# A change to a kernel

A Trainium2 kernel in raw Bass. Each change is traced through the code before it is run; then its result is given, and at the end why.

## The inputs

The reference program's inputs, by name, type and shape:

~~~text
x: float32 [15625, 64]
src: int32 [250000]
dst: int32 [250000]
edge_weight: float32 [250000]
L1_gnn_W_self1: float32 [64, 64]
L1_gnn_W_neigh1: float32 [64, 64]
L1_gnn_b1: float32 [64]
L1_gnn_W_self2: float32 [64, 64]
L1_gnn_W_neigh2: float32 [64, 64]
L1_gnn_b2: float32 [64]
~~~

## The kernel

This version passes the check below. Parts that the changes do not touch are left out, as marked.

~~~python
from contextlib import ExitStack
import numpy as np
import concourse.bass as bass
from concourse import mybir
F32 = mybir.dt.float32
I32 = mybir.dt.int32
U16 = mybir.dt.uint16
BF16 = mybir.dt.bfloat16
ALU = mybir.AluOpType
ACT = mybir.ActivationFunctionType
AX = mybir.AxisListType
P = 128
N, D, E = 15625, 64, 250000
LIGHT, SAGE = 3, 2
LAYERS = LIGHT + SAGE
EPS = 1e-5
SB = 2
BN = SB * P
NB = -(-N // BN)
G = NB * SB
WHOLE = N // P
NPAD = G * P
ROWS = -(-E // P)
FULL = E // P
LAST = E - FULL * P
CH = 16
BODY = 2 * CH
ITEMS = -(-(ROWS + NB - 1) // BODY) * BODY
RCH = -(-ROWS // CH)
SETS = -(-ITEMS // P)
SLOTS = SETS * P
RING = P
SEMS = 2 * CH
HOTS = 8
LOOKAHEAD = 4
BANKS = 4
COUNT_P, COUNT_F = 125, E // 125
DVE_COUNTS = 33
BUFS = 4
NOWHERE = 1 << 20
DB = 4
STEPS = G // DB
Q = 4
PART = [0, 32, 64, 96, G]
assert RCH % 2 == 1 and STEPS % 2 == 1 and ROWS % SEMS == 2 and RING >= NB + 4 * CH
XNODES = 3
TOTAL = 2
def build_program(nc, x, src, dst, edge_weight, w_self1, w_neigh1, b1, w_self2, w_neigh2, b2, out):
    table = [x] + [nc.dram_tensor(f"table{l}", (NPAD, D), F32, kind="Internal").ap() for l in range(1, LAYERS)]
    table_p = [None] + [t.rearrange("(p g) d -> p g d", p=P) for t in table[1:]]
    edges = nc.dram_tensor("edges", (SLOTS, 2 * P), I32, kind="Internal").ap()
    edges_a = edges.rearrange("r (a e) -> r a e", a=2)
    ctx = ExitStack()
    with ctx:
        def sb(name, shape, dt=F32):
            return ctx.enter_context(nc.sbuf_tensor(name, shape, dt))
        def ps(name, shape, dt=F32):
            return ctx.enter_context(nc.psum_tensor(name, shape, dt))
        def sem(name):
            return ctx.enter_context(nc.semaphore(name))
        nodes = sb("nodes", [P, 4, G, D])
        degree = sb("degree", [P, G])
# ... lines 63 to 65 left out
        index = sb("index", [P, 2, CH], I32)
        edge_c = sb("edge_c", [P, 2, CH, 2])
        msg = sb("msg", [P, RING, D + 1])
        hot = sb("hot", [P, HOTS, BN])
        ident = sb("ident", [P, P])
        ones = sb("ones", [P, P])
# ... lines 72 to 74 left out
        count = sb("count", [P, NB + 1])
# ... lines 76 to 89 left out
        block_i = sb("block_i", [P, NB], I32)
# ... lines 91 to 102 left out
        sum_f = sb("sum_f", [P, G])
# ... lines 104 to 112 left out
        dst_i = room[0:COUNT_P, 0:COUNT_F].bitcast(I32)
        dst_f = room[0:COUNT_P, COUNT_F:2 * COUNT_F]
        at = 2 * COUNT_F
        below = room[0:COUNT_P, at:at + COUNT_F // 2].bitcast(BF16)
        signs = room[0:COUNT_P, at + COUNT_F // 2:at + COUNT_F].bitcast(BF16)
        at += COUNT_F
        tail = room[0:SLOTS - FULL, at:at + 2 * P].bitcast(I32).rearrange("p (a e) -> p a e", a=2)
        at += 2 * P
        src_x = room[:, at:at + SLOTS // 2].bitcast(U16)
        begun, slips = (room[:, n * SETS * (NB - 1):(n + 1) * SETS * (NB - 1)].rearrange("p (k b) -> p k b", k=SETS)
                        for n in range(2))
        src_rows, low, high = (nodes[:, 0, :, :].rearrange("p g d -> p (g d)")[:, n * SLOTS:(n + 1) * SLOTS].bitcast(I32)
                               for n in range(3))
        src_f = nodes[:, XNODES, :, :].rearrange("p g d -> p (g d)")[:, 0:SLOTS]
        iota_p = ps("iota_p", [P, BN])
        sums = [ps(f"sums{i}", [P, 512]) for i in range(BANKS)]
        stage = [ps(f"stage{i}", [P, 512]) for i in range(3)]
        x_in, dst_in, par_in, tail_in, edges_out, src_in = (
            sem(n) for n in ("x_in", "dst_in", "par_in", "tail_in", "edges_out", "src_in"))
        pads_set, tail_set, iota_set, item_set, ident_set = (
            sem(n) for n in ("pads_set", "tail_set", "iota_set", "item_set", "ident_set"))
        dve_chain = sem("dve_chain")
        src_split, src_done, src_T, src_tab = (sem(n) for n in ("src_split", "src_done", "src_T", "src_tab"))
        starts_set, signed = sem("starts_set"), sem("signed")
        counted, edge_sum, rows_set, regs_ready, regs_T, regs_copied, regs_in = (
            sem(n) for n in ("counted", "edge_sum", "rows_set", "regs_ready", "regs_T", "regs_copied", "regs_in"))
        picked, row_done, row_T = sem("picked"), sem("row_done"), sem("row_T")
        rows_in = [sem(f"rows_in{h}") for h in range(BUFS)]
        tab_done = sem("tab_done")
        total_set = sem("total_set")
        cleared = sem("cleared")
        layer_in = sem("layer_in")
        idx_ready = sem("idx_ready")
        landed = [sem(f"landed{j}") for j in range(SEMS)]
        rows_landed = sem("rows_landed")
        cols_in = sem("cols_in")
        hot_ready = sem("hot_ready")
# ... lines 150 to 152 left out
        paced = sem("paced")
        centred, squared, var_set, std_set, normed = (sem(n) for n in ("centred", "squared", "var_set", "std_set", "normed"))
        mean_ready, node_ready, catT_ready = sem("mean_ready"), sem("node_ready"), sem("catT_ready")
        cat_T = sem("cat_T")
        dense_done, dense_out = sem("dense_done"), sem("dense_out")
        out_done = sem("out_done")
        block = ctx.enter_context(nc.Block())
        def steps(eng, body):
            with eng.Fori(0, STEPS // 2) as two:
                body(two * 2, 0)
                body(two * 2 + 1, 1)
            body(STEPS - 1, 0)
        @block.sync
        def _(sp):
            rows_k = src[0:(SETS - 1) * P * P].rearrange("(k p e) -> p k e", p=P, e=P)
            into = src_rows.rearrange("p (k e) -> p k e", k=SETS)
            sp.dma_start(into[:, 0:SETS - 1, :], rows_k).then_inc(src_in, 16)
            sp.wait_ge(pads_set, 1)
            r0 = (SETS - 1) * P
            sp.dma_start(into[0:FULL - r0, SETS - 1, :], src[r0 * P:FULL * P].rearrange("(r e) -> r e", e=P)).then_inc(src_in, 16)
            sp.dma_start(into[FULL - r0:FULL - r0 + 1, SETS - 1, 0:LAST],
                         src[FULL * P:E].rearrange("(r e) -> r e", r=1)).then_inc(src_in, 16)
            sp.dma_start(dst_i, dst.rearrange("(p f) -> p f", p=COUNT_P)).then_inc(dst_in, 16)
            lists = (dst, edge_weight.bitcast(I32))
            for a, arr in enumerate(lists):
                sp.dma_start(edges_a[0:FULL, a, :], arr[0:FULL * P].rearrange("(r e) -> r e", e=P)).then_inc(edges_out, 16)
            sp.wait_ge(tail_set, 2)
            for a, arr in enumerate(lists):
                sp.dma_start(tail[0:1, a, 0:LAST], arr[FULL * P:E].rearrange("(r e) -> r e", r=1)).then_inc(tail_in, 16)
            sp.wait_ge(tail_in, 32)
            sp.dma_start(edges_a[FULL:SLOTS, :, :], tail).then_inc(edges_out, 16)
            sp.wait_ge(src_T, SETS // 4)
            sp.wait_ge(pads_set, 2)
            sp.dma_start(nodes[:, XNODES, 0:WHOLE, :], x[0:WHOLE * P, :].rearrange("(g p) d -> p g d", p=P)).then_inc(x_in, 16)
            sp.dma_start(nodes[0:N - WHOLE * P, XNODES, WHOLE, :], x[WHOLE * P:N, :]).then_inc(x_in, 16)
            for l, (ws, wn, b) in enumerate(((w_self1, w_neigh1, b1), (w_self2, w_neigh2, b2))):
                sp.dma_start(weights[0:D, l, :], ws).then_inc(par_in, 16)
                sp.dma_start(weights[D:2 * D, l, :], wn).then_inc(par_in, 16)
                for g in range(DB):
                    sp.dma_start(bias[:, l, g, :], b.rearrange("(r d) -> r d", r=1)).then_inc(par_in, 16)
            def relay(layer):
                def row(j, use):
                    sp.wait_ge(landed[j], use * 16)
                    sp.sem_inc(rows_landed, 1)
                uses = [len(range(j, ROWS, SEMS)) for j in range(SEMS)]
                with sp.Fori(0, ROWS // SEMS) as turn:
                    for j in range(SEMS):
                        row(j, turn + (layer * uses[j] + 1))
                for j in range(ROWS % SEMS):
                    row(j, (layer + 1) * uses[j])
            for l in range(LAYERS):
                relay(l)
                for q in range(Q):
                    if l == LIGHT - 1:
                        sp.wait_ge(normed, q + 1)
                        sp.dma_start(table_p[LIGHT][:, PART[q]:PART[q + 1], :],
                                     nodes[:, TOTAL, PART[q]:PART[q + 1], :]).then_inc(layer_in, 16)
                    if l == LIGHT:
                        sp.wait_ge(dense_out, 2 + PART[q + 1] // DB)
                        sp.dma_start(table_p[LIGHT + 1][:, PART[q]:PART[q + 1], :],
                                     nodes[:, XNODES, PART[q]:PART[q + 1], :]).then_inc(layer_in, 16)
                    if l == LIGHT + 1:
                        sp.wait_ge(normed, Q + q + 1)
                        g0, g1 = PART[q], min(PART[q + 1], WHOLE)
                        sp.dma_start(out[g0 * P:g1 * P, :].rearrange("(g p) d -> p g d", p=P),
                                     nodes[:, TOTAL, g0:g1, :]).then_inc(out_done, 16)
            sp.dma_start(out[WHOLE * P:N, :], nodes[0:N - WHOLE * P, TOTAL, WHOLE, :]).then_inc(out_done, 16)
            sp.wait_ge(out_done, 16 * (Q + 1))
            sp.wait_ge(layer_in, 16 * Q * (LAYERS - 1))
        @block.gpsimd
        def _(pool):
            pool.memset(src_rows[:, (SETS - 1) * P:SLOTS], 0).then_inc(pads_set, 1)
            for a, fill in enumerate((NOWHERE, 0)):
                pool.memset(tail[:, a, :], fill).then_inc(tail_set, 1)
            pool.memset(nodes[:, XNODES, WHOLE:G, :], 0.0).then_inc(pads_set, 1)
            pool.iota(iota_i, [[1, BN]], base=0, channel_multiplier=0).then_inc(iota_set, 1)
            pool.memset(ident[:, :], 0.0).then_inc(ident_set, 1)
            pool.wait_ge(ident_set, 1)
            pool.affine_select(out=ident[:, :], in_=ident[:, :], compare_op=ALU.not_equal, fill=1.0, base=0,
                               pattern=[[-1, P]], channel_multiplier=1).then_inc(ident_set, 1)
            pool.iota(block_i[:, :], [[BN, NB]], base=0, channel_multiplier=0).then_inc(item_set, 1)
            pool.iota(item_i[:, :], [[P, SETS]], base=0, channel_multiplier=1).then_inc(item_set, 1)
            def gather_chunk(layer, c, q, first):
                pool.wait_ge(idx_ready, c + (layer * RCH + 1))
                if not first:
                    pool.wait_ge(items_done, c * CH + (layer * ITEMS + CH - RING + NB + HOTS))
                    pool.sem_inc(paced, 1)
                for j in range(CH if not isinstance(c, int) else min(CH, ROWS - c * CH)):
                    pool.indirect_dma_start(msg[:, q * CH + j, 0:D], None, table[layer],
                                            bass.IndirectOffsetOnAxis(index[:, q % 2, j:j + 1], axis=0)
                                            ).then_inc(landed[q % 2 * CH + j], 16)
            per = RING // CH
            for l in range(LAYERS):
                if l:
                    pool.wait_ge(layer_in, l * Q * 16)
                for q in range(per):
                    gather_chunk(l, q, q, True)
                if l == 0:
                    pool.wait_ge(edges_out, 48)
                    pool.wait_ge(rows_set, 1)
                    with pool.Fori(0, SETS // BUFS) as some:
                        for h in range(BUFS):
                            pool.wait_ge(tab_done, some * BUFS + (h + 1))
                            pool.tensor_copy(pick[:, h:h + 1], row_of[:, bass.ds(some * BUFS + h, 1)]).then_inc(picked, 1)
                            pool.wait_ge(picked, some * BUFS + (h + 1))
                            pool.sem_inc(paced, 1)
                            pool.indirect_dma_start(rows[:, h, :, :].rearrange("p a e -> p (a e)"), None, edges,
                                                    bass.IndirectOffsetOnAxis(pick[:, h:h + 1], axis=0)).then_inc(rows_in[h], 16)
                with pool.Fori(1, RCH // per) as turn:
                    for q in range(per):
                        gather_chunk(l, turn * per + q, q, False)
                for c in range(RCH // per * per, RCH):
                    gather_chunk(l, c, c % per, False)
                if l >= LIGHT:
                    src_of = TOTAL if l == LIGHT else XNODES
                    def copy(n, h):
                        pool.wait_ge(cat_T, n + ((l - LIGHT) * STEPS + 1))
                        pool.tensor_copy(both[:, h, :, 0:D], nodes[:, src_of, bass.ds(n * DB, DB), :]).then_inc(node_ready, 1)
                    steps(pool, copy)
        @block.tensor
        def _(pe):
            pe.wait_ge(ident_set, 2)
            for four in range(2 * SETS // 4):
                if four % (SETS // 4) == 0:
                    pe.wait_ge(src_done, 1 + four // (SETS // 4))
                rows_f = src_f if four < SETS // 4 else high.bitcast(F32)
                if four >= 2:
                    pe.wait_ge(src_tab, four - 1)
                for k in range(4):
                    c = (four % (SETS // 4) * 4 + k) * P
                    tr = nc.tensor.transpose(stage[four % 2][:, k * P:(k + 1) * P], rows_f[:, c:c + P], ident[:, :])
                tr.then_inc(src_T, 1)
            pe.wait_ge(counted, 2)
            nc.tensor.matmul(stage[2][:, 0:NB + 1], ones[:, :], count[:, :], start=True, stop=True).then_inc(edge_sum, 1)
            pe.wait_ge(regs_ready, 1)
            nc.tensor.transpose(stage[2][0:3 * SETS, 0:P], regs_f[:, :, :].rearrange("p a k -> p (a k)"), ident[:, :]).then_inc(regs_T, 1)
            with pe.Fori(0, SETS // BUFS) as some:
                for h in range(BUFS):
                    pe.wait_ge(row_done, some * BUFS + (h + 1))
                    pe.wait_ge(tab_done, some * BUFS + (h + 1))
                    nc.tensor.transpose(sums[h][:, 0:P], rowf[:, h, :], ident[:, :])
                    nc.tensor.transpose(sums[h][:, P:2 * P], rows[:, h, 1, :].bitcast(F32), ident[:, :]).then_inc(row_T, 1)
            pe.wait_ge(regs_in, 48)
            flat = msg[:, :, :].rearrange("p r d -> p (r d)")
            def slots(at):
                return nc.values_load_multi_w_load_instructions(
                    item_regs[1:2, bass.ds(at, CH)], engines=[mybir.EngineType.PE], min_val=0, max_val=(RING - 1) * (D + 1),
                    skip_runtime_bounds_check_because="a slot is a row's low bits")[1]
            def rows_needed(at):
                return nc.values_load_multi_w_load_instructions(
                    item_regs[2:3, bass.ds(at + 3, CH // 4, 4)], engines=[mybir.EngineType.PE], min_val=1, max_val=ROWS)[1]
            def sum_layer(layer, width):
                with pe.Fori(0, ITEMS // BODY) as turn:
                    i = turn * BODY + layer * ITEMS
                    for h in range(2):
                        at = slots(turn * BODY + h * CH)
                        need = rows_needed(turn * BODY + h * CH)
                        for jj in range(CH):
                            j = h * CH + jj
                            if j % 4 == 0:
                                pe.wait_ge(rows_landed, need[jj // 4] + layer * ROWS)
                            if j % 2 == 0:
                                pe.wait_ge(bank_free, i + (j + 2))
                                pe.wait_ge(hot_ready, i + (j + 2))
                            for g in range(SB):
                                mm = nc.tensor.matmul(sums[j % BANKS][:, g * width:(g + 1) * width],
# ... lines 319 to 321 left out
            def dense(l):
                def turn_over(n, h):
                    t = n + l * STEPS
                    pe.wait_ge(mean_ready, t + 1)
                    pe.wait_ge(node_ready, t + 1)
                    pe.wait_ge(catT_ready, t + 1)
                    for g in range(DB):
                        tr = nc.tensor.transpose(stage[h][:, g * P:(g + 1) * P], both[:, h, g, :], ident[:, :])
                    tr.then_inc(cat_T, 1)
                def product(n, h):
                    t = n + l * STEPS
                    pe.wait_ge(catT_ready, t + 3)
                    pe.wait_ge(dense_out, t + 1)
                    nc.tensor.matmul(sums[h][:, 0:DB * D], ones[0:1, :], bias[:, l, :, :].rearrange("p g d -> p (g d)"),
                                     start=True, stop=False)
# ... lines 337 to 353 left out
            sum_layer(LIGHT, D + 1)
            pe.wait_ge(par_in, 16 * 2 * (2 + DB))
            dense(0)
            sum_layer(LIGHT + 1, D)
            dense(1)
        @block.scalar
        def _(act):
            def node_row(n):
                return nodes[:, n, :, :].rearrange("p g d -> p (g d)")
            def clear(n):
                nc.scalar.activation(node_row(n), zero[:, 0:1].to_broadcast([P, G * D]), ACT.Copy).then_inc(cleared, 1)
            def src_columns(n):
                to = (src_x if n < SETS // 4 else src_t[:, :])
                c = n % (SETS // 4) * 512
                act.wait_ge(src_T, n + 1)
                nc.scalar.activation(to[:, c:c + 512], stage[n % 2][:, :], ACT.Copy).then_inc(src_tab, 1)
            def index_chunk(layer, c, h):
                act.wait_ge(rows_landed, c * CH + (layer * ROWS - CH + 1))
                nc.scalar.activation(index[:, h, :], (src_t[:, :] if layer else src_x)[:, bass.ds(c * CH, CH)],
                                     ACT.Copy).then_inc(idx_ready, 1)
            def index_chunks(layer, c0, c1):
                with act.Fori(c0 // 2, c1 // 2) as two:
                    index_chunk(layer, two * 2 + 1, 1)
                    index_chunk(layer, two * 2 + 2, 0)
            for n in range(SETS // 4):
                src_columns(n)
            act.wait_ge(src_tab, SETS // 4)
            nc.scalar.activation(index[:, 0, :], src_x[:, 0:CH], ACT.Copy).then_inc(idx_ready, 1)
            for n in range(SETS // 4, 2 * SETS // 4):
                src_columns(n)
            act.wait_ge(starts_set, 2)
            early = RING // CH
            for b in range(DVE_COUNTS, NB):
                c = (b - DVE_COUNTS) // 4 + 1
                if (b - DVE_COUNTS) % 4 == 0 and c < early:
                    index_chunk(0, c, c % 2)
                if b > DVE_COUNTS:
                    act.wait_ge(signed, b - DVE_COUNTS)
                nc.scalar.activation(signs, dst_f, ACT.Sign, bias=starts[0:COUNT_P, b:b + 1], scale=-1.0,
                                     accum_out=below_act[0:COUNT_P, b:b + 1]).then_inc(signed, 1)
            act.wait_ge(x_in, 32)
            nc.scalar.activation(node_row(TOTAL), node_row(XNODES), ACT.Copy, scale=float(LIGHT + 2)).then_inc(total_set, 1)
            clear(0)
            for c in range(min(len(range(DVE_COUNTS, NB, 4)) + 1, early), early + 1):
                index_chunk(0, c, c % 2)
            act.wait_ge(regs_T, 1)
            nc.scalar.activation(regs_i, stage[2][0:3 * SETS, 0:P], ACT.Copy).then_inc(regs_copied, 1)
            act.wait_ge(regs_copied, 1)
            for n in range(3):
                act.dma_start(item_regs[n:n + 1, :].rearrange("r (k p) -> r k p", k=SETS),
                              regs_i[n * SETS:(n + 1) * SETS, :]).then_inc(regs_in, 16)
            with act.Fori(0, SETS // BUFS) as some:
                for h in range(BUFS):
                    act.wait_ge(row_T, some * BUFS + (h + 1))
                    nc.scalar.activation(edge_t[:, bass.ds((some * BUFS + h) * P, P), :].rearrange("p c a -> p a c"),
                                         sums[h][:, 0:2 * P].rearrange("p (a c) -> p a c", a=2), ACT.Copy).then_inc(tab_done, 1)
            def norm(n, squares, scale):
                for q in range(Q):
                    gs = slice(PART[q], PART[q + 1])
                    act.wait_ge(centred, n * Q + q + 1)
                    nc.scalar.activation(nodes[:, squares, gs, :], nodes[:, TOTAL, gs, :], ACT.Square).then_inc(squared, 1)
                for q in range(Q):
                    gs = slice(PART[q], PART[q + 1])
                    act.wait_ge(var_set, n * Q + q + 1)
                    nc.scalar.activation(rstd[:, gs], rstd[:, gs], ACT.Sqrt, scale=scale).then_inc(std_set, 1)
            def dense(l, to, func):
                def columns(n, h):
                    t = n + l * STEPS
                    act.wait_ge(cat_T, t + 3)
                    nc.scalar.activation(bothT[:, h, :], stage[h][:, :], ACT.Copy).then_inc(catT_ready, 1)
                def result(n, h):
                    act.wait_ge(dense_done, n + (l * STEPS + 1))
                    nc.scalar.activation(nodes[:, to, bass.ds(n * DB, DB), :],
                                         sums[h][:, 0:DB * D].rearrange("p (g d) -> p g d", g=DB), func).then_inc(dense_out, 1)
                columns(0, 0)
                with act.Fori(0, STEPS // 2) as two:
                    columns(two * 2 + 1, 1)
                    result(two * 2, 0)
                    columns(two * 2 + 2, 0)
                    result(two * 2 + 1, 1)
                result(STEPS - 1, 0)
            for l in range(LAYERS):
                if l:
                    act.wait_ge(rows_landed, l * ROWS)
                    nc.scalar.activation(index[:, 0, :], src_t[:, 0:CH], ACT.Copy).then_inc(idx_ready, 1)
                index_chunks(l, 0 if l else early, RCH)
                if l == 0:
                    act.wait_ge(tab_done, BUFS + SETS)
                    act.wait_ge(idx_ready, RCH)
                    clear(1)
                if l in (1, 2):
                    act.wait_ge(summed, l)
                    clear(l - 1)
                if l < LIGHT - 1:
                    for q in range(Q):
# ... lines 449 to 463 left out
        def _(dve):
            chained = [0]
            def link(ins):
                chained[0] += 1
                ins.then_inc(dve_chain, 1)
                dve.wait_ge(dve_chain, chained[0])
            nc.vector.memset(ones[:, :], 1.0)
# ... lines 471 to 473 left out
            nc.vector.memset(item_at[:, 0:1], 0.0)
            nc.vector.memset(msg[:, :, D:D + 1], 1.0)
            link(nc.vector.memset(count[:, :], 0.0))
            link(nc.vector.memset(count[0:COUNT_P, NB:NB + 1], float(COUNT_F)))
            dve.sem_inc(items_done, HOTS)
            dve.sem_inc(bank_free, BANKS)
            dve.sem_inc(tab_done, BUFS)
            for ready in (cat_T, catT_ready, dense_out):
                dve.sem_inc(ready, 2)
            dve.wait_ge(src_in, 48)
            nc.vector.tensor_copy(src_f, src_rows).then_inc(src_done, 1)
            dve.wait_ge(dst_in, 16)
            dve.wait_ge(item_set, 1)
            nc.vector.tensor_scalar(starts[:, :], block_i[:, :], -0.5, None, ALU.add).then_inc(starts_set, 1)
            link(nc.vector.tensor_copy(dst_f, dst_i))
            dve.sem_inc(starts_set, 1)
            nc.vector.tensor_scalar(low, src_rows, P - 1, None, ALU.bitwise_and).then_inc(src_split, 1)
            nc.vector.tensor_scalar(high, src_rows, 7, None, ALU.arith_shift_right).then_inc(src_split, 1)
            dve.wait_ge(src_split, 2)
            nc.vector.scalar_tensor_tensor(high.bitcast(F32), low, float(G), high, ALU.mult, ALU.add).then_inc(src_done, 1)
            for b in range(1, DVE_COUNTS):
                link(nc.vector.tensor_scalar(below, dst_f, float(BN * b), None, ALU.is_lt, ALU.add,
                                             accum_out=count[0:COUNT_P, b:b + 1]))
            dve.sem_inc(counted, 1)
            dve.wait_ge(iota_set, 1)
            nc.vector.tensor_copy(iota_p[:, :], iota_i)
            dve.wait_ge(signed, NB - DVE_COUNTS)
            nc.vector.tensor_scalar(count[0:COUNT_P, DVE_COUNTS:NB], below_act[0:COUNT_P, DVE_COUNTS:NB], 0.5, COUNT_F / 2,
                                    ALU.mult, ALU.add).then_inc(counted, 1)
            dve.wait_ge(edge_sum, 1)
            link(nc.vector.tensor_copy(edge_at[:, :], stage[2][:, 0:NB + 1]))
# ... lines 505 to 517 left out
            link(nc.vector.tensor_tensor(slip[:, :], lag[:, 1:NB], lag[:, 0:NB - 1], ALU.subtract))
            dve.wait_ge(item_set, 2)
            link(nc.vector.tensor_copy(item_f[:, :], item_i[:, :]))
            wide = [P, SETS, NB - 1]
# ... lines 522 to 534 left out
            link(nc.vector.tensor_scalar(held_i[:, :], held_i[:, :], RING - 1, None, ALU.bitwise_and))
            nc.vector.tensor_scalar(regs_f[:, 1, :], held_i[:, :], float(D + 1), None, ALU.mult).then_inc(regs_ready, 1)
            with dve.Fori(0, SETS // BUFS) as some:
                for h in range(BUFS):
                    dve.wait_ge(rows_in[h], some * 16 + 16)
                    dve.wait_ge(tab_done, some * BUFS + (h + 1))
                    nc.vector.tensor_scalar(rowf[:, h, :], rows[:, h, 0, :], first_dst[:, bass.ds(some * BUFS + h, 1)], None,
                                            ALU.subtract).then_inc(row_done, 1)
            dve.wait_ge(tab_done, BUFS + SETS)
            dve.wait_ge(regs_in, 48)
            dve.wait_ge(total_set, 1)
            def columns(layer, at, chunk, h):
                nc.vector.tensor_copy(edge_c[:, h, :, :], edge_t[:, bass.ds(at, CH), :]).then_inc(cols_in, 1)
                dve.wait_ge(cols_in, chunk + (layer * (ITEMS // CH) + 1))
            def one_hot(j):
                c = edge_c[:, j // CH % 2, j % CH, :]
                nc.vector.tensor_scalar(hot[:, j % HOTS, :], iota_p[:, :], c[:, 0:1], c[:, 1:2],
                                        ALU.is_equal, ALU.mult).then_inc(hot_ready, 1)
            def add_layer(layer, to, degrees):
                width = D + 1 if degrees else D
                def body(turn, last):
                    i = turn * BODY + layer * ITEMS
                    for h in range(2):
                        groups = nc.values_load_multi_w_load_instructions(
                            item_regs[0:1, bass.ds(turn * BODY + h * CH, CH)], engines=[mybir.EngineType.DVE],
                            min_val=0, max_val=G - SB,
                            skip_runtime_bounds_check_because="a block's first group is below G by construction")[1]
                        for jj in range(CH):
                            j = h * CH + jj
                            ahead = j + LOOKAHEAD
                            if not (last and ahead >= BODY):
                                if ahead % CH == 0:
                                    columns(layer, turn * BODY + ahead, turn * 2 + ahead // CH, ahead // CH % 2)
                                if j % 2 == 0:
                                    dve.wait_ge(items_done, i + (ahead + 2))
                                one_hot(ahead)
                            if j % 2 == 0:
                                dve.wait_ge(items_done, i + (HOTS + j + 2))
                            dve.wait_ge(bank_free, i + (BANKS + j))
                            got = sums[j % BANKS][:, 0:SB * width].rearrange("p (g d) -> p g d", g=SB)
                            if degrees:
                                d = degree[:, bass.ds(groups[jj], SB)]
                                nc.vector.tensor_tensor(d, d, got[:, :, D], ALU.add).then_inc(deg_added, 1)
                            s = (nodes[:, to, bass.ds(groups[jj], SB), :] if isinstance(to, int) else
                                 nodes[:, bass.ds(to, 1), bass.ds(groups[jj], SB), :].rearrange("p l g d -> p (l g) d"))
                            nc.vector.tensor_tensor(s, s, got[:, :, 0:D], ALU.add).then_inc(bank_free, 1)
                columns(layer, 0, 0, 0)
                for k in range(LOOKAHEAD):
# ... lines 583 to 587 left out
            with dve.Fori(0, LIGHT - 1) as l:
                dve.wait_ge(cleared, l + 1)
                add_layer(l, l, False)
                nc.vector.tensor_tensor(nodes[:, TOTAL, :, :], nodes[:, TOTAL, :, :],
                                        nodes[:, bass.ds(l, 1), :, :].rearrange("p l g d -> p (l g) d"), ALU.add).then_inc(summed, 1)
                dve.wait_ge(summed, l + 1)
            add_layer(LIGHT - 1, TOTAL, False)
            def norm(n):
                def wide(v, q):
                    return v.unsqueeze(2).to_broadcast([P, PART[q + 1] - PART[q], D])
                for q in range(Q):
                    gs = slice(PART[q], PART[q + 1])
                    if n == 1:
                        dve.wait_ge(dense_out, 2 + STEPS + PART[q + 1] // DB)
                    link(nc.vector.tensor_reduce(sum_f[:, gs], nodes[:, TOTAL, gs, :], AX.X, ALU.add))
                    link(nc.vector.tensor_scalar(stage[2][:, gs], sum_f[:, gs], 1.0 / D, None, ALU.mult))
                    nc.vector.tensor_tensor(nodes[:, TOTAL, gs, :], nodes[:, TOTAL, gs, :], wide(stage[2][:, gs], q),
                                            ALU.subtract).then_inc(centred, 1)
                for q in range(Q):
                    gs = slice(PART[q], PART[q + 1])
                    dve.wait_ge(squared, n * Q + q + 1)
                    link(nc.vector.tensor_reduce(sum_f[:, gs], nodes[:, XNODES if n == 0 else 0, gs, :], AX.X, ALU.add))
                    nc.vector.tensor_scalar(rstd[:, gs], sum_f[:, gs], 1.0 / (D * (LIGHT + 1) ** 2) if n == 0 else 1.0 / D, EPS,
                                            ALU.mult, ALU.add).then_inc(var_set, 1)
                for q in range(Q):
                    gs = slice(PART[q], PART[q + 1])
                    dve.wait_ge(std_set, n * Q + q + 1)
                    link(nc.vector.reciprocal(stage[2][:, gs], rstd[:, gs]))
                    nc.vector.tensor_tensor(nodes[:, TOTAL, gs, :], nodes[:, TOTAL, gs, :], wide(stage[2][:, gs], q),
                                            ALU.mult).then_inc(normed, 1)
            norm(0)
            link(nc.vector.memset(edge_t[:, :, 1], 1.0))
# ... lines 620 to 625 left out
            def means(l, half):
                def step(n, h):
                    dve.wait_ge(cat_T, n + (l * STEPS + 1))
                    gs = bass.ds(n * DB, DB)
                    nc.vector.tensor_tensor(both[:, h, :, D:2 * D], nodes[:, half, gs, :],
                                            stage[2][:, gs].unsqueeze(2).to_broadcast([P, DB, D]), ALU.mult).then_inc(mean_ready, 1)
                steps(dve, step)
            means(0, 0)
# ... lines 634 to 637 left out
ARGS = ["x", "src", "dst", "edge_weight", "L1_gnn_W_self1", "L1_gnn_W_neigh1", "L1_gnn_b1",
        "L1_gnn_W_self2", "L1_gnn_W_neigh2", "L1_gnn_b2"]
def kernel(**inputs):
# ... lines 641 to 644 left out
    for name in ARGS:
        a = np.ascontiguousarray(inputs[name])
        arrays[f"in_{name}"] = a
        args.append(nc.dram_tensor(f"in_{name}", a.shape, mybir.dt.from_np(a.dtype), kind="ExternalInput").ap())
    args.append(nc.dram_tensor("out", (N, D), F32, kind="ExternalOutput").ap())
# ... lines 650 to 653 left out
~~~

## The check

Each version is built for the chip and then run in the instruction-level simulator with its race detector on. The run must end, and the outputs must be finite and agree with the reference within bounds. A version can fail by a data race, a semaphore race, a deadlock, NaN or inf, wrong values, a read of memory that it has not written, or a refusal by the build. The simulator fills memory that was never written with NaN and refuses most reads of bytes that still belong to an earlier tile.

## Change 1, to the kernel above

~~~diff
--- before.py
+++ after.py
@@ -36,6 +36,7 @@
 BANKS = 4
 COUNT_P, COUNT_F = 125, E // 125
 DVE_COUNTS = 33
+TABLES_AT = 5
 BUFS = 4
 NOWHERE = 1 << 20
 DB = 4
@@ -50,6 +51,8 @@
     table_p = [None] + [t.rearrange("(p g) d -> p g d", p=P) for t in table[1:]]
     edges = nc.dram_tensor("edges", (SLOTS, 2 * P), I32, kind="Internal").ap()
     edges_a = edges.rearrange("r (a e) -> r a e", a=2)
+    by_block = nc.dram_tensor("by_block", (3 * E, 1), I32, kind="Internal").ap()
+    by_block_a = by_block.rearrange("(a e) o -> a (e o)", a=3)
     ctx = ExitStack()
     with ctx:
         def sb(name, shape, dt=F32):
@@ -124,6 +127,19 @@
         src_rows, low, high = (nodes[:, 0, :, :].rearrange("p g d -> p (g d)")[:, n * SLOTS:(n + 1) * SLOTS].bitcast(I32)
                                for n in range(3))
         src_f = nodes[:, XNODES, :, :].rearrange("p g d -> p (g d)")[:, 0:SLOTS]
+        next_dst = sb("next_dst", [COUNT_P, 1], I32)
+        falls = sb("falls", [P, 2])
+        unsorted_i = sb("unsorted_i", [1, 1], I32)
+        before = hot[:, 0, 0:P]
+        reached = hot[:, 1, 0:NB + 1]
+        inside = hot[:, 2, 0:NB]
+        filled_to = hot[:, 3, 0:NB]
+        rank = hot[:, 4, 0:NB]
+        place = hot[:, 5, 0:1]
+        dst_e = hot[:, 5, 1:2]
+        lists_at = hot[:, 5, 4:7]
+        edge_e = hot[:, 6, 0:3].bitcast(I32)
+        place_i = hot[:, 7, 0:3].bitcast(I32)
         iota_p = ps("iota_p", [P, BN])
         sums = [ps(f"sums{i}", [P, 512]) for i in range(BANKS)]
         stage = [ps(f"stage{i}", [P, 512]) for i in range(3)]
@@ -133,6 +149,10 @@
             sem(n) for n in ("pads_set", "tail_set", "iota_set", "item_set", "ident_set"))
         dve_chain = sem("dve_chain")
         src_split, src_done, src_T, src_tab = (sem(n) for n in ("src_split", "src_done", "src_T", "src_tab"))
+        falls_set, falls_sum, order_known, next_in = (sem(n) for n in ("falls_set", "falls_sum", "order_known", "next_in"))
+        before_set, sort_chain, sort_count, edge_in, inside_set, ranked, placed, scattered, resorted = (
+            sem(n) for n in ("before_set", "sort_chain", "sort_count", "edge_in", "inside_set", "ranked", "placed",
+                             "scattered", "resorted"))
         starts_set, signed = sem("starts_set"), sem("signed")
         counted, edge_sum, rows_set, regs_ready, regs_T, regs_copied, regs_in = (
             sem(n) for n in ("counted", "edge_sum", "rows_set", "regs_ready", "regs_T", "regs_copied", "regs_in"))
@@ -162,17 +182,27 @@
                 body(two * 2, 0)
                 body(two * 2 + 1, 1)
             body(STEPS - 1, 0)
+        def if_unsorted(eng):
+            eng.wait_ge(order_known, 1)
+            return eng.If(eng.value_load(unsorted_i[0:1, 0:1], min_val=0, max_val=E) > 0)
+        def each_row(eng, body):
+            with eng.Fori(0, FULL) as r:
+                body(r, P)
+            body(FULL, LAST)
         @block.sync
         def _(sp):
-            rows_k = src[0:(SETS - 1) * P * P].rearrange("(k p e) -> p k e", p=P, e=P)
-            into = src_rows.rearrange("p (k e) -> p k e", k=SETS)
-            sp.dma_start(into[:, 0:SETS - 1, :], rows_k).then_inc(src_in, 16)
+            sp.dma_start(dst_i, dst.rearrange("(p f) -> p f", p=COUNT_P)).then_inc(dst_in, 16)
+            sp.dma_start(next_dst[0:COUNT_P - 1, :], dst.rearrange("(p f) -> p f", p=COUNT_P)[1:COUNT_P, 0:1],
+                         allow_slow_non_contiguous=True).then_inc(next_in, 16)
+            def load_src_rows(list_, signal):
+                into = src_rows.rearrange("p (k e) -> p k e", k=SETS)
+                r0 = (SETS - 1) * P
+                sp.dma_start(into[:, 0:SETS - 1, :], list_[0:r0 * P].rearrange("(k p e) -> p k e", p=P, e=P)).then_inc(signal, 16)
+                sp.dma_start(into[0:FULL - r0, SETS - 1, :], list_[r0 * P:FULL * P].rearrange("(r e) -> r e", e=P)).then_inc(signal, 16)
+                sp.dma_start(into[FULL - r0:FULL - r0 + 1, SETS - 1, 0:LAST],
+                             list_[FULL * P:E].rearrange("(r e) -> r e", r=1)).then_inc(signal, 16)
             sp.wait_ge(pads_set, 1)
-            r0 = (SETS - 1) * P
-            sp.dma_start(into[0:FULL - r0, SETS - 1, :], src[r0 * P:FULL * P].rearrange("(r e) -> r e", e=P)).then_inc(src_in, 16)
-            sp.dma_start(into[FULL - r0:FULL - r0 + 1, SETS - 1, 0:LAST],
-                         src[FULL * P:E].rearrange("(r e) -> r e", r=1)).then_inc(src_in, 16)
-            sp.dma_start(dst_i, dst.rearrange("(p f) -> p f", p=COUNT_P)).then_inc(dst_in, 16)
+            load_src_rows(src, src_in)
             lists = (dst, edge_weight.bitcast(I32))
             for a, arr in enumerate(lists):
                 sp.dma_start(edges_a[0:FULL, a, :], arr[0:FULL * P].rearrange("(r e) -> r e", e=P)).then_inc(edges_out, 16)
@@ -181,6 +211,21 @@
                 sp.dma_start(tail[0:1, a, 0:LAST], arr[FULL * P:E].rearrange("(r e) -> r e", r=1)).then_inc(tail_in, 16)
             sp.wait_ge(tail_in, 32)
             sp.dma_start(edges_a[FULL:SLOTS, :, :], tail).then_inc(edges_out, 16)
+            with if_unsorted(sp):
+                def load(r, n):
+                    for a, arr in enumerate((src, dst, edge_weight.bitcast(I32))):
+                        sp.wait_ge(scattered, r * 48 + 16)
+                        at = bass.ds(r * P, n)
+                        sp.dma_start(edge_e[0:n, a:a + 1], arr[at].rearrange("(p o) -> p o", o=1)).then_inc(edge_in, 16)
+                each_row(sp, load)
+                sp.wait_ge(scattered, ROWS * 48 + 16)
+                sp.wait_ge(edges_out, 48)
+                sp.wait_ge(src_in, 48)
+                load_src_rows(by_block_a[0], resorted)
+                for a in range(2):
+                    sp.dma_start(edges_a[0:FULL, a, :], by_block_a[1 + a, 0:FULL * P].rearrange("(r e) -> r e", e=P)).then_inc(resorted, 16)
+                    sp.dma_start(edges_a[FULL:ROWS, a, 0:LAST], by_block_a[1 + a, FULL * P:E].rearrange("(r e) -> r e", r=1)).then_inc(resorted, 16)
+                sp.wait_ge(resorted, 16 * 7)
             sp.wait_ge(src_T, SETS // 4)
             sp.wait_ge(pads_set, 2)
             sp.dma_start(nodes[:, XNODES, 0:WHOLE, :], x[0:WHOLE * P, :].rearrange("(g p) d -> p g d", p=P)).then_inc(x_in, 16)
@@ -232,6 +277,20 @@
                                pattern=[[-1, P]], channel_multiplier=1).then_inc(ident_set, 1)
             pool.iota(block_i[:, :], [[BN, NB]], base=0, channel_multiplier=0).then_inc(item_set, 1)
             pool.iota(item_i[:, :], [[P, SETS]], base=0, channel_multiplier=1).then_inc(item_set, 1)
+            with if_unsorted(pool):
+                pool.memset(before, 0.0).then_inc(before_set, 1)
+                pool.wait_ge(before_set, 1)
+                pool.affine_select(out=before, in_=before, compare_op=ALU.is_ge, fill=1.0, base=0,
+                                   pattern=[[-1, P]], channel_multiplier=1).then_inc(before_set, 1)
+                pool.sem_inc(scattered, 16)
+                def scatter(r, n):
+                    pool.wait_ge(placed, r + 1)
+                    pool.sem_inc(paced, 1)
+                    for a in range(3):
+                        pool.indirect_dma_start(by_block, bass.IndirectOffsetOnAxis(place_i[0:n, a:a + 1], axis=0),
+                                                edge_e[0:n, a:a + 1], None).then_inc(scattered, 16)
+                each_row(pool, scatter)
+                pool.wait_ge(resorted, 16 * 7)
             def gather_chunk(layer, c, q, first):
                 pool.wait_ge(idx_ready, c + (layer * RCH + 1))
                 if not first:
@@ -245,7 +304,7 @@
             for l in range(LAYERS):
                 if l:
                     pool.wait_ge(layer_in, l * Q * 16)
-                for q in range(per):
+                for q in range(TABLES_AT if l == 0 else per):
                     gather_chunk(l, q, q, True)
                 if l == 0:
                     pool.wait_ge(edges_out, 48)
@@ -258,6 +317,8 @@
                             pool.sem_inc(paced, 1)
                             pool.indirect_dma_start(rows[:, h, :, :].rearrange("p a e -> p (a e)"), None, edges,
                                                     bass.IndirectOffsetOnAxis(pick[:, h:h + 1], axis=0)).then_inc(rows_in[h], 16)
+                    for q in range(TABLES_AT, per):
+                        gather_chunk(l, q, q, True)
                 with pool.Fori(1, RCH // per) as turn:
                     for q in range(per):
                         gather_chunk(l, turn * per + q, q, False)
@@ -271,6 +332,17 @@
                     steps(pool, copy)
         @block.tensor
         def _(pe):
+            pe.wait_ge(falls_set, 1)
+            nc.tensor.matmul(stage[2][:, 0:2], ones[:, :], falls[:, :], start=True, stop=True).then_inc(falls_sum, 1)
+            with if_unsorted(pe):
+                pe.wait_ge(sort_count, 1)
+                nc.tensor.matmul(stage[0][:, 0:NB + 1], ones[:, :], count[:, :], start=True, stop=True).then_inc(ranked, 1)
+                pe.wait_ge(before_set, 2)
+                def rank_edges(r, n):
+                    pe.wait_ge(inside_set, r + 1)
+                    nc.tensor.matmul(stage[0][0:n, 0:NB], before[0:n, 0:n], inside[0:n, :], start=True, stop=True)
+                    nc.tensor.matmul(stage[1][:, 0:NB], ones[0:n, :], inside[0:n, :], start=True, stop=True).then_inc(ranked, 1)
+                each_row(pe, rank_edges)
             pe.wait_ge(ident_set, 2)
             for four in range(2 * SETS // 4):
                 if four % (SETS // 4) == 0:
@@ -382,7 +454,7 @@
             for n in range(SETS // 4, 2 * SETS // 4):
                 src_columns(n)
             act.wait_ge(starts_set, 2)
-            early = RING // CH
+            early = TABLES_AT + 1
             for b in range(DVE_COUNTS, NB):
                 c = (b - DVE_COUNTS) // 4 + 1
                 if (b - DVE_COUNTS) % 4 == 0 and c < early:
@@ -394,7 +466,7 @@
             act.wait_ge(x_in, 32)
             nc.scalar.activation(node_row(TOTAL), node_row(XNODES), ACT.Copy, scale=float(LIGHT + 2)).then_inc(total_set, 1)
             clear(0)
-            for c in range(min(len(range(DVE_COUNTS, NB, 4)) + 1, early), early + 1):
+            for c in range(min(len(range(DVE_COUNTS, NB, 4)) + 1, early), early):
                 index_chunk(0, c, c % 2)
             act.wait_ge(regs_T, 1)
             nc.scalar.activation(regs_i, stage[2][0:3 * SETS, 0:P], ACT.Copy).then_inc(regs_copied, 1)
@@ -407,6 +479,8 @@
                     act.wait_ge(row_T, some * BUFS + (h + 1))
                     nc.scalar.activation(edge_t[:, bass.ds((some * BUFS + h) * P, P), :].rearrange("p c a -> p a c"),
                                          sums[h][:, 0:2 * P].rearrange("p (a c) -> p a c", a=2), ACT.Copy).then_inc(tab_done, 1)
+            for c in range(early, RING // CH + 1):
+                index_chunk(0, c, c % 2)
             def norm(n, squares, scale):
                 for q in range(Q):
                     gs = slice(PART[q], PART[q + 1])
@@ -480,13 +554,61 @@
             dve.sem_inc(tab_done, BUFS)
             for ready in (cat_T, catT_ready, dense_out):
                 dve.sem_inc(ready, 2)
+            link(nc.vector.memset(falls[:, :], 0.0))
+            dve.wait_ge(dst_in, 16)
+            link(nc.vector.tensor_copy(dst_f, dst_i))
+            dve.sem_inc(starts_set, 1)
+            link(nc.vector.tensor_tensor(below[:, 0:COUNT_F - 1], dst_f[:, 0:COUNT_F - 1], dst_f[:, 1:COUNT_F], ALU.is_gt))
+            link(nc.vector.tensor_reduce(falls[0:COUNT_P, 0:1], below[:, 0:COUNT_F - 1], AX.X, ALU.max))
+            dve.wait_ge(next_in, 16)
+            nc.vector.tensor_tensor(falls[0:COUNT_P - 1, 1:2], dst_f[0:COUNT_P - 1, COUNT_F - 1:COUNT_F],
+                                    next_dst[0:COUNT_P - 1, :], ALU.is_gt).then_inc(falls_set, 1)
+            dve.wait_ge(item_set, 1)
+            link(nc.vector.tensor_scalar(starts[:, :], block_i[:, :], -0.5, None, ALU.add))
+            dve.sem_inc(starts_set, 1)
+            dve.wait_ge(falls_sum, 1)
+            link(nc.vector.tensor_reduce(sum_f[:, 0:1], stage[2][:, 0:2], AX.X, ALU.add))
+            nc.vector.tensor_copy(unsorted_i[:, :], sum_f[0:1, 0:1]).then_inc(order_known, 1)
+            with if_unsorted(dve):
+                sorted_ = [0]
+                def step(ins, base=None):
+                    sorted_[0] += 1
+                    ins.then_inc(sort_chain, 1)
+                    dve.wait_ge(sort_chain, sorted_[0] if base is None else base + sorted_[0])
+                with dve.Fori(1, NB) as b:
+                    nc.vector.tensor_scalar(below, dst_f, starts[0:COUNT_P, bass.ds(b, 1)], None, ALU.is_lt, ALU.add,
+                                            accum_out=count[0:COUNT_P, bass.ds(b, 1)]).then_inc(sort_chain, 1)
+                    dve.wait_ge(sort_chain, b)
+                sorted_[0] = NB - 1
+                dve.sem_inc(sort_count, 1)
+                dve.wait_ge(ranked, 1)
+                step(nc.vector.tensor_copy(filled_to, stage[0][:, 0:NB]))
+                for a in range(3):
+                    step(nc.vector.memset(lists_at[:, a:a + 1], float(a * E)))
+                step(nc.vector.memset(reached, 0.0))
+                lead, per_row = sorted_[0], 8
+                def place_edges(r, n):
+                    base = r * per_row + lead
+                    sorted_[0] = 0
+                    dve.wait_ge(edge_in, r * 48 + 48)
+                    step(nc.vector.tensor_copy(dst_e[0:n, :], edge_e[0:n, 1:2]), base)
+                    step(nc.vector.tensor_scalar(reached[0:n, 0:NB], starts[0:n, :], dst_e[0:n, :], None, ALU.is_lt), base)
+                    nc.vector.tensor_tensor(inside[0:n, :], reached[0:n, 0:NB], reached[0:n, 1:NB + 1], ALU.subtract).then_inc(inside_set, 1)
+                    dve.wait_ge(inside_set, r + 1)
+                    dve.wait_ge(ranked, r + 2)
+                    step(nc.vector.tensor_tensor(rank[0:n, :], filled_to[0:n, :], stage[0][0:n, 0:NB], ALU.add), base)
+                    step(nc.vector.tensor_tensor(rank[0:n, :], rank[0:n, :], inside[0:n, :], ALU.mult), base)
+                    step(nc.vector.tensor_reduce(place[0:n, :], rank[0:n, :], AX.X, ALU.add), base)
+                    step(nc.vector.tensor_tensor(filled_to, filled_to, stage[1][:, 0:NB], ALU.add), base)
+                    step(nc.vector.tensor_scalar(rank[0:n, 0:3], lists_at[0:n, :], place[0:n, :], None, ALU.add), base)
+                    dve.wait_ge(scattered, r * 48 + 16)
+                    step(nc.vector.tensor_copy(place_i[0:n, :], rank[0:n, 0:3]), base)
+                    dve.sem_inc(placed, 1)
+                    assert sorted_[0] == per_row
+                each_row(dve, place_edges)
+                dve.wait_ge(resorted, 16 * 7)
             dve.wait_ge(src_in, 48)
             nc.vector.tensor_copy(src_f, src_rows).then_inc(src_done, 1)
-            dve.wait_ge(dst_in, 16)
-            dve.wait_ge(item_set, 1)
-            nc.vector.tensor_scalar(starts[:, :], block_i[:, :], -0.5, None, ALU.add).then_inc(starts_set, 1)
-            link(nc.vector.tensor_copy(dst_f, dst_i))
-            dve.sem_inc(starts_set, 1)
             nc.vector.tensor_scalar(low, src_rows, P - 1, None, ALU.bitwise_and).then_inc(src_split, 1)
             nc.vector.tensor_scalar(high, src_rows, 7, None, ALU.arith_shift_right).then_inc(src_split, 1)
             dve.wait_ge(src_split, 2)
~~~

### Trace

1. The diff, hunk by hunk.
 - Constants: `TABLES_AT = 5`.
 - DRAM: `by_block` (3E, 1).
 - SBUF: `next_dst`, `falls`, `unsorted_i`; views `before` to `place_i` on `hot` slots 0 to 7.
 - Semaphores: thirteen for the fall test and the sort.
 - Helpers: `if_unsorted`, `each_row`.
 - sync: dst loaded first, `next_dst` load, `load_src_rows`, an If with per-row loads and reloads.
 - gpsimd: an If with the `before` mask and the scatters; first-layer gathers split at `TABLES_AT`.
 - tensor: fall sum into `stage[2]`; an If using `stage[0]`, `stage[1]`.
 - scalar: `early = TABLES_AT + 1`; the chunk loop after the clear ends at `early`; a new loop `range(early, RING // CH + 1)` after the table loop.
 - vector: fall test, `starts` and `dst_f` moved up, an If with the sort.

2. Sizes. BN = 256, NB = 62, G = 124, COUNT_F = 2000, ROWS = 1954, FULL = 1953, LAST = 16, RCH = 123, CH = 16, `per` = RING // CH = 8. The SBUF growth is a few words per partition, so a space sum is skipped.

3. Fall test. Are the operands written before they are read? `falls` is zeroed under `link`. `dst_f` follows `dve.wait_ge(dst_in, 16)`. `next_dst[0:124]` follows `dve.wait_ge(next_in, 16)`, and only rows 0:124 are read. `falls_set` rides on the last write. PE then sums into `stage[2][:, 0:2]`, and VectorE reads it after `dve.wait_ge(falls_sum, 1)`. The later PE write to `stage[2]` waits `counted` 2, which VectorE raises after that read. `unsorted_i` is read only behind `order_known` 1. No gap here.

4. Moved waits. `starts_set` still reaches 2: one `sem_inc` after the linked `dst_f` and one after the linked `starts`. ScalarE's `act.wait_ge(starts_set, 2)` covers both. `item_set` is raised by gpsimd before its If, `dst_in` and `next_in` come from the first two sync DMAs, and `falls_sum` comes from PE before its If, so `order_known` depends on nothing that an engine issues behind its wait for it. The fall test therefore cannot hang.

5. Sort branch, handshakes. Row 0: sync waits `scattered` 16 (gpsimd's `sem_inc`), and three loads bring `edge_in` to 48. VectorE waits 48, sets `inside_set` 1, then waits `ranked` 2 (one from the counts, one from row 0). Counted by the code's increments alone, the three scatters behind `placed` 1 bring `scattered` to 64. Row 1 waits 64 and 96. A middle row 1000 waits `scattered` 48016. The last row, 1953 with n = 16, is followed by a wait for 1954·48 + 16. Three DMAs share each count, but only the full sum is awaited, which agrees with the Trainium skill, DMA page, on intermediate values saying nothing.

6. Sort branch, values. `affine_select` keeps 0 where k − m ≥ 0 and fills 1 where k < m, so `before` counts earlier edges of the row. The chain has lead 61 + 1 + 3 + 1 = 66 and eight steps per row, matching `per_row`. Places stay below 750000, exact in fp32. `resorted` gets 3 + 4 DMAs = 112, as awaited. Each PSUM operand is the only PSUM input of its VectorE instruction.

7. Gather split on gpsimd. In layer 0, chunks 0 to 4 go out, then the `rows` loop, then chunks 5 to 7, then the Fori from 8. Chunk c waits `idx_ready` c + 1.

8. Index chunks on ScalarE before the tables. `early` = 6. Chunk 0 comes first; in the counts loop c = (b − 33) // 4 + 1 runs 1 to 8 but `c < early` leaves 1 to 5. The next loop is `range(min(9, 6), 6)`, empty. That makes six increments, chunks 0 to 5. Chunk 5 waits `rows_landed` 65, the first row of chunk 4, which is gathered before the tables. Could the split hang? No: chunk 4 is before the table loop on gpsimd.

9. After the tables. `range(6, 9)` issues chunks 6, 7, 8, with waits 81, 97, 113. Chunk 5's gather needs `idx_ready` 6, already given, so these advance. `idx_ready` is 9.

10. Where does the steady loop resume? The unchanged line `index_chunks(l, 0 if l else early, RCH)` calls `act.Fori(c0 // 2, c1 // 2)`. Before the change, `early` = 8 gave `two` from 4, so chunks 9 and 10 came first, right after chunk 8. Now `early` = 6 gives `two` from 3: `index_chunk(layer, 7, 1)` and `index_chunk(layer, 8, 0)` run again. The printed lines contain no other assignment to `early`, and the call stands in printed code. Chunks 7 and 8 are therefore written twice.

11. The second write of chunk 7 goes to `index[:, 1, :]`. Its own wait is `rows_landed` 7·16 − 16 + 1 = 97; the preceding chunk 8 on the same engine waited 113. A count of 113 proves rows 0 to 112 landed, i.e. only the first row of chunk 7. The gathers of rows 113 to 127 read `index[:, 1, 1:16]`, and nothing orders the ScalarE write after them. The pair is unordered in every schedule, though the bytes rewritten are equal.

12. The second write of chunk 8, to `index[:, 0, :]`, waits 113, while chunk 8's gathers, released by `idx_ready` 9, read that half. Again nothing orders them.

13. The count is now two ahead. The tenth increment is chunk 7 again, yet gpsimd's chunk 9 accepts `idx_ready` ≥ 10 as its own. Its gathers may read `index[:, 1, :]` with chunk 7's rows, while the true chunk 9 write waits only for `rows_landed` 129, the first row of chunk 8. So a write and a read of one half are unordered, and wrong rows can also be gathered. The same slip lasts through the layer: increments total 1 + 5 + 3 + 116 = 125 against RCH = 123, and layer 1's waits `c + RCH + 1` start two ahead.

14. Can it hang instead? Each ScalarE wait is on rows that gpsimd can still issue, since the surplus only releases gathers earlier. `act.wait_ge(idx_ready, RCH)` is met. `idx_ready` is raised by one engine only, so no competing increments appear.

15. `add_layer` and `sum_layer` are partly left out; they do not touch `index` in the printed lines, and the finding does not rest on them.

16. Forecast. The build has no printed ground to refuse. The certain fault is the unordered rewrite of `index` against the gathers that read it, met early in layer 0. Wrong values from chunk 9 on would follow, but the race detector should report the access pair first.

Verdict before the run: it fails with a data race (chance of passing: 4 in 100).

### Result

The version failed with a data race.

~~~text
RaceCondition: Single-core race (core 0)
WRITE(index) without proper synchronization with prior op READ(index) that updates landed17 to 64, but this WRITE only waited on landed17 >= 48.
Prior Instruction I-1049 :  PL DMACopy out=[dt.float32@msg_set+7345:[[8320, 128], [1, 64]]] in=[dt.float32@in_x_set:[[64, 15625], [1, 64]], dt.int32@index_set+17:[[32, 128], [1, 1]], R[Pool_last_index_1047]] queue=qPoolDynamic mode=Copy oob_is_err=True cce_op=AluOpType.bypass single_packet=False ant_dge_precooked=False  update:S[landed17]+=16
Current Instruction I-7491 : ACT Activation out=[dt.int32@index_set+16:[[32, 128], [1, 16]]] in=[dt.uint16@nodes_set:R[Activation_tmp_7489][[63488, 128], [1, 16]], 0, 1, 0] func=ActivationFunctionType.Copy  update:S[idx_ready]++1
~~~

## Trying a fix

Steps 10 and 11 found this fault. `landed17` at 64 is the fourth odd-chunk gather in slot 17, row 113 of chunk 7; the ScalarE write to `index_set+16` waited only for 48, chunk 5. The steady loop must start from `RING // CH`, whatever `early` is.

~~~diff
--- before.py
+++ after.py
@@ -511,5 +511,5 @@
                     act.wait_ge(rows_landed, l * ROWS)
                     nc.scalar.activation(index[:, 0, :], src_t[:, 0:CH], ACT.Copy).then_inc(idx_ready, 1)
-                index_chunks(l, 0 if l else early, RCH)
+                index_chunks(l, 0 if l else RING // CH, RCH)
                 if l == 0:
                     act.wait_ge(tab_done, BUFS + SETS)
~~~

Layer 0 now writes chunks 0 to 5, then 6 to 8, then 9 to 122: 6 + 3 + 114 = 123 increments, equal to `RCH`. Each write again waits past every row of the chunk two earlier, and gpsimd's counts match its chunks. No space is added. Chunks 6 to 8 depend on chunks 5 to 7, which gpsimd gathers after the tables, so no cycle appears. The remaining risk is a fault in the sort branch or the left-out lines that this race hid. Chance of passing: 83 in 100.

The patched version passed the check.

The run confirms the single changed line: the rewrite of chunks 7 and 8 is gone and the count is back at `RCH` = 123. It cures the fault, adds no wait and keeps the early tables and the sort branch. The try's "must start from `RING // CH`" holds for layer 0 alone; later layers start at 0. The patched version was not run on a chip.

## Why change 1 failed

The deciding rule is read from the checker's message: a write has to be ordered after the earlier reads of the same bytes, and a read by a DMA counts as finished at its semaphore's full count, here `landed17` at 64. Before the change, `early` equalled `RING // CH`, so the steady loop resumed just after the last chunk written. On a chip the two surplus `idx_ready` increments could let chunk 9's gathers read indices not yet written (not run).

The trace in hindsight. The forecast was right. Step 10 decided it, and step 11 named the reported pair. Step 16 overstates: "Wrong values from chunk 9 on would follow". The code only permits them: chunk 9's gathers also wait for `items_done` 102, and ScalarE may have written chunk 9 by then, as step 13's "may" allowed. The result settles the chunk 7 rewrite; the chunk 8 rewrite and the early chunk 9 release were not reported. The patched version has neither, since its loop starts at chunk 9.

To carry over. When a change alters a constant that ends a prologue, check each later loop that starts from the same constant, and recount its semaphore increments against the total the consumer expects.
